# A change to a kernel

A Trainium2 kernel in raw Bass. Each change is traced through the code before it is run; then its result is given, and at the end why.

## The inputs

From the reference program:

~~~python
kernel_name = 'mk_vit_tower_postln_d1_tok_img768_r4_76e0e3'
~~~

The reference program's inputs, by name, type and shape:

~~~text
x: float32 [64, 3, 112, 112]
L0_tok_W: float32 [192, 768]
L0_attn_w_attn: float32 [192, 576]
L0_attn_b_attn: float32 [576]
L0_attn_w_proj: float32 [192, 192]
L0_attn_b_proj: float32 [192]
L0_attn_rel_emb: float32 [511, 16]
L0_ffn_Wg: float32 [8, 192]
L0_ffn_bg: float32 [8]
L0_ffn_Wqkv: float32 [576, 192]
L0_ffn_bqkv: float32 [576]
L0_ffn_Wproj: float32 [192, 192]
L0_ffn_bproj: float32 [192]
L0_ffn_A: float32 [8, 16, 192]
L0_ffn_ba: float32 [8, 16]
L0_ffn_Bm: float32 [8, 576, 16]
L0_ffn_bb: float32 [8, 576]
~~~

## The kernel

This version passes the check below. Parts that the changes do not touch are left out, as marked.

~~~python
from contextlib import ExitStack
import concourse.bass as bass
from concourse import mybir
F32 = mybir.dt.float32
BF16 = mybir.dt.bfloat16
U32 = mybir.dt.uint32
ALU = mybir.AluOpType
ACT = mybir.ActivationFunctionType
AX = mybir.AxisListType
S = 49
T = 2 * S
TILES = 32
TOK = TILES * T
NB = 128
BLOCKS = (TOK + NB - 1) // NB
E = 192
C = 96
H = 12
KX = 6
NE = 8
R = 16
ER = NE * R
PB = 64
PP = PB + S
TAIL = 64 + S + 1
RING = 6 * T
LEAD = 8
XS = 5
OS = 3
SCALE = 0.25
LORA_SCALE = 2.0
EPS = 1e-5
NEG = -1e30
POS = 4 * NB
V0 = 384
def first_token(b):
    return NB * b
def tokens(b):
    return min(NB, TOK - NB * b)
def last_tile(b):
    return (NB * b + tokens(b) - 1) // T
def first_use(b):
    return max(0, -(-(NB * b - T + 1) // T))
def block_of(t):
    return (T * t + T - 1) // NB
CHAINS = [(1, t) for t in range(LEAD)]
# ... lines 47 to 49 left out
SLOT1 = [CHAINS.index((1, t)) for t in range(TILES)]
SLOT2 = [CHAINS.index((2, t)) for t in range(TILES)]
def by_slot(slots):
    return lambda n: [b for b in range(BLOCKS) if slots[b] == n]
START = [SLOT1[first_use(b)] for b in range(BLOCKS)]
DONE1 = [SLOT1[last_tile(b)] + (b == BLOCKS - 1) for b in range(BLOCKS)]
DONE2 = [SLOT2[last_tile(b)] + (b == BLOCKS - 1) for b in range(BLOCKS)]
embeds = by_slot([n - 3 for n in START])
turns = by_slot([n - 2 for n in START])
out1 = by_slot([n + 2 for n in DONE1])
turns1 = by_slot([n + 3 for n in DONE1])
routers = by_slot([n + 4 for n in DONE1])
combines = by_slot([n + 4 for n in DONE1])
qk2s = by_slot([n + 6 for n in DONE1])
out2 = by_slot([n + 2 for n in DONE2])
FIRST = min(START) - 3
SLOTS = max(DONE2) + 3
def attention(n):
    return CHAINS[n] if 0 <= n < len(CHAINS) else (0, 0)
def pieces(b):
    slot, n = first_token(b) % RING, tokens(b)
    head = min(n, RING - slot)
    return [(slot, 0, head)] + ([(0, head, n - head)] if n > head else [])
def build(nc, x, tok_w, w1a_in, w1b_in, pos_in, const_in, p1_in, lora_in, w2_in, b2_in, p2_in, out):
    with ExitStack() as ctx:
        def sb(name, shape, dt=F32):
            return ctx.enter_context(nc.sbuf_tensor(name, shape, dt))
        def sem(name):
            return ctx.enter_context(nc.semaphore(name))
        ps = ctx.enter_context(nc.psum_tensor("ps", [128, 8, 512], F32))
# ... lines 80 to 89 left out
        w1a = sb("w1a", [128, 3 * E])
        w1b = sb("w1b", [128, 3 * E])
        p1 = sb("p1", [C + 1, 2, E])
        lora = sb("lora", [C + 1, 2, ER + NE])
        w2 = sb("w2", [C + 1 + NE, 2, 3 * E])
        b2 = sb("b2", [ER, 3 * E])
        p2 = sb("p2", [C + 1, 2, E])
        h = sb("h", [128, BLOCKS, E])
        ht0 = sb("ht0", [128, TOK])
        tail = sb("tail", [128, TOK])
        yt = sb("yt", [C + 1, 2, TOK])
        h1t = sb("h1t", [C + 1 + NE, 2, TOK])
        hwt = sb("hwt", [ER, TOK])
        class Layer:
            def __init__(self, n):
                self.q = sb(f"q{n}", [64, 3, RING])
                self.k = sb(f"k{n}", [64, 3, RING])
                self.kbd = [sb(f"kbd{n}_{u}", [64, 2, 3, T]) for u in range(2)]
                self.vbd = [sb(f"vbd{n}_{u}", [PP, 2, E]) for u in range(2)]
                self.res = [sb(f"res{n}_{u}", [128, E]) for u in range(2)]
                self.st = sb(f"st{n}", [128, 6])
                self.pad = sb(f"pad{n}", [1, 1])
                self.mv = sb(f"mv{n}", [128, BLOCKS, 2])
                self.lnv = sb(f"lnv{n}", [128, BLOCKS])
                self.rstd = sb(f"rstd{n}", [128, BLOCKS])
                self.shift = sb(f"shift{n}", [128, BLOCKS])
                self.qk_done = sem(f"qk_done{n}")
                self.qk_ready = sem(f"qk_ready{n}")
                self.kbd_ready = sem(f"kbd_ready{n}")
                self.v_done = sem(f"v_done{n}")
                self.v_ready = sem(f"v_ready{n}")
                self.proj_done = sem(f"proj_done{n}")
                self.res_ready = sem(f"res_ready{n}")
                self.st_ready = sem(f"st_ready{n}")
                self.mv_ready = sem(f"mv_ready{n}")
                self.lnv_ready = sem(f"lnv_ready{n}")
                self.rstd_ready = sem(f"rstd_ready{n}")
                self.shift_ready = sem(f"shift_ready{n}")
                self.ln_ready = sem(f"ln_ready{n}")
        L1 = Layer(1)
        L2 = Layer(2)
# ... lines 131 to 156 left out
        pv_done = sem("pv_done")
# ... lines 158 to 161 left out
        ht_ready = sem("ht_ready")
# ... lines 163 to 170 left out
        hwt_ready = sem("hwt_ready")
# ... lines 172 to 175 left out
        w1a_loaded = sem("w1a_loaded")
        w1b_loaded = sem("w1b_loaded")
        pos_loaded = [sem(f"pos_loaded{u}") for u in range(2)]
        p1_loaded = sem("p1_loaded")
        lora_loaded = sem("lora_loaded")
        w2_loaded = sem("w2_loaded")
        b2_loaded = sem("b2_loaded")
# ... lines 183 to 186 left out
        ones_ready = sem("ones_ready")
        zeros_ready = sem("zeros_ready")
        block = ctx.enter_context(nc.Block())
        @block.sync
        def _(sp):
            def load_x(b):
                sp.dma_start(xs[:, b % XS], x[b]).then_inc(x_loaded[b % XS], 16)
            for u in range(3):
                sp.dma_start(xs[:, 0, 2 * u:2 * u + 2], x[0, :, 2 * u:2 * u + 2]).then_inc(x0_loaded[u], 16)
            load_x(1)
            sp.dma_start(w1a[:], w1a_in).then_inc(w1a_loaded, 16)
            sp.dma_start(w1b[:], w1b_in).then_inc(w1b_loaded, 16)
            sp.dma_start(tail[64:128, 0:POS], pos_in[:, 0:POS]).then_inc(pos_loaded[0], 16)
            load_x(2)
            load_x(3)
            sp.dma_start(p1[:], p1_in).then_inc(p1_loaded, 16)
            sp.dma_start(tail[64:128, POS:TOK], pos_in[:, POS:TOK]).then_inc(pos_loaded[1], 16)
            sp.dma_start(lora[:], lora_in).then_inc(lora_loaded, 16)
            load_x(4)
            sp.dma_start(w2[:], w2_in).then_inc(w2_loaded, 16)
            sp.dma_start(b2[:], b2_in).then_inc(b2_loaded, 16)
            sp.dma_start(p2[:], p2_in).then_inc(p2_loaded, 16)
            for n in range(FIRST, SLOTS):
                for b in embeds(n):
                    if b + XS < BLOCKS:
                        sp.wait_ge(emb_done, b + 1)
                        load_x(b + XS)
                for b in out2(n):
                    k = tokens(b)
                    sp.wait_ge(L2.ln_ready, b + 1)
                    sp.dma_start(out[first_token(b):first_token(b) + k], o_sb[b % OS][0:k]
                                 ).then_inc(out_stored[b % OS], 16)
            for u in range(OS):
                sp.wait_ge(out_stored[u], 16 * len(range(u, BLOCKS, OS)))
        @block.gpsimd
        def _(pool):
            nc.gpsimd.memset(causal[:], 0.0).then_inc(pool_step, 1)
            pool.wait_ge(pool_step, 1)
            cz = causal[:].rearrange("p (h j) -> p h j", h=6)
            for p0 in (0, PB):
                nc.gpsimd.affine_select(out=cz[p0:p0 + 64], in_=cz[p0:p0 + 64], compare_op=ALU.is_ge, fill=NEG,
                                        base=0, pattern=[[0, 6], [-1, S]], channel_multiplier=1
                                        ).then_inc(pool_step, 1)
            pool.wait_ge(pool_step, 3)
            nc.gpsimd.memset(eps_col[:], EPS)
            pool.wait_ge(const_loaded, 16)
            nc.gpsimd.tensor_copy(ident2_bf[:], ident2).then_inc(masks_ready, 1)
            def block_diagonal(n):
                layer, t = attention(n)
                if not layer:
                    return
                L, slot_of = (L1, SLOT1) if layer == 1 else (L2, SLOT2)
                pool.wait_ge(L.qk_ready, block_of(t) + 1)
                if t >= 2:
                    pool.wait_ge(scores_done, slot_of[t - 2] + 1)
                at = T * t % RING
                for e in range(2):
                    last = nc.gpsimd.tensor_scalar(L.kbd[t % 2][:, e], L.k[:, :, at:at + T], kmask[:, e:e + 1], 1.0,
                                                   ALU.mult, ALU.mult)
                last.then_inc(L.kbd_ready, 1)
            def normalise(L, b, to):
                k = tokens(b)
                pool.wait_ge(L.rstd_ready, b + 1)
                nc.gpsimd.tensor_scalar(L.shift[0:k, b:b + 1], L.mv[0:k, b, 0:1], L.rstd[0:k, b:b + 1], -1.0,
                                        ALU.mult, ALU.mult).then_inc(L.shift_ready, 1)
                pool.wait_ge(L.shift_ready, b + 1)
                nc.gpsimd.tensor_scalar(to, L.res[b % 2][0:k], L.rstd[0:k, b:b + 1], L.shift[0:k, b:b + 1],
                                        ALU.mult, ALU.add).then_inc(L.ln_ready, 1)
            block_diagonal(0)
            block_diagonal(1)
            for n in range(SLOTS):
                for b in out1(n):
                    normalise(L1, b, h[0:tokens(b), b, :])
                for b in out2(n):
                    if b >= OS:
                        pool.wait_ge(out_stored[b % OS], 16 * (b // OS))
                    normalise(L2, b, o_sb[b % OS][0:tokens(b)])
                block_diagonal(n + 2)
        @block.tensor
        def _(pe):
            def embed(b, free):
                k = tokens(b)
                if free:
                    pe.wait_ge(*free)
                if b > 0:
                    pe.wait_ge(x_loaded[b % XS], 16 * ((b - 1) // XS + 1 if b % XS == 0 else b // XS + 1))
                for m in range(KX):
                    if b == 0 and m % 2 == 0:
                        pe.wait_ge(x0_loaded[m // 2], 16)
                        pe.wait_ge(tokw_loaded[m // 2], 16)
                    last = nc.tensor.matmul(ps[0:k, 5, 0:E], xs[:, b % XS, m, 0:k], tokw[:, m, :],
                                            start=(m == 0), stop=(m == KX - 1))
                last.then_inc(emb_done, 1)
                return h_ready, b + 1
            def transpose_h(b, free):
                k = tokens(b)
                if free:
                    pe.wait_ge(*free)
                pe.wait_ge(h_ready, b + 1)
                if b == 0:
                    pe.wait_ge(const_loaded, 16)
                nc.tensor.transpose(ps[:, 6, 0:k], h[0:k, b, 0:128], ident[0:k, 0:k])
                nc.tensor.transpose(ps[0:64, 6, 128:128 + k], h[0:k, b, 128:E], ident[0:k, 0:k]
                                    ).then_inc(htr_done, 1)
                return ht_ready, b + 1
            def project_qk1(b, free):
                k, lo = tokens(b), first_token(b)
                if free:
                    pe.wait_ge(*free)
                pe.wait_ge(ht_ready, b + 1)
                if b == 0:
                    pe.wait_ge(w1a_loaded, 16)
                    pe.wait_ge(w1b_loaded, 16)
                    pe.wait_ge(pos_loaded[0], 16)
                if lo + k > POS >= lo:
                    pe.wait_ge(pos_loaded[1], 16)
                for m in range(3):
                    nc.tensor.matmul(ps[:, 4, m * NB:m * NB + k], w1a[:, m * 128:(m + 1) * 128],
                                     ht0[:, lo:lo + k], start=True, stop=False)
                    last = nc.tensor.matmul(ps[:, 4, m * NB:m * NB + k], w1b[0:TAIL, m * 128:(m + 1) * 128],
                                            tail[0:TAIL, lo:lo + k], start=False, stop=True)
                last.then_inc(L1.qk_done, 1)
                return L1.qk_ready, b + 1
            def project_qk2(b, free):
                k, lo = tokens(b), first_token(b)
                if free:
                    pe.wait_ge(*free)
                pe.wait_ge(hwt_ready, b + 1)
                if b == 0:
                    pe.wait_ge(w2_loaded, 16)
                    pe.wait_ge(b2_loaded, 16)
                for m in range(3):
                    cols = slice(m * 128, (m + 1) * 128)
                    nc.tensor.matmul(ps[:, 4, m * NB:m * NB + k], w2[0:C, 1, cols], h1t[0:C, 1, lo:lo + k],
                                     start=True, stop=False)
                    nc.tensor.matmul(ps[:, 4, m * NB:m * NB + k], w2[:, 0, cols], h1t[:, 0, lo:lo + k],
                                     start=False, stop=False)
                    last = nc.tensor.matmul(ps[:, 4, m * NB:m * NB + k], b2[:, cols], hwt[:, lo:lo + k],
                                            start=False, stop=True)
                last.then_inc(L2.qk_done, 1)
                return L2.qk_ready, b + 1
            def scores(L, t, n):
# ... lines 329 to 338 left out
                for m in range(3):
                    for half in range(2):
                        for s in range(2):
                            last = nc.tensor.matmul(
                                ps[s * PB:s * PB + S, half, m * T:(m + 1) * T],
                                L.q[32 * half:32 * half + 32, m, at + s * S:at + (s + 1) * S],
                                L.kbd[t % 2][32 * half:32 * half + 32, :, m, s * S:(s + 1) * S],
                                start=(L is L2), stop=(L is L2 or m == 2))
                last.then_inc(scores_done, 1)
            def project_v(L, t, parts, free):
                if free:
                    pe.wait_ge(*free)
                for m, (src, w) in enumerate(parts):
                    for s in range(2):
                        for e in range(2):
                            last = nc.tensor.matmul(ps[e * PB:e * PB + S, 6, s * C:(s + 1) * C],
                                                    src[:, T * t + s * S:T * t + (s + 1) * S],
                                                    w[:, V0 + e * C:V0 + (e + 1) * C],
                                                    start=(m == 0 and s == 0),
                                                    stop=(m == len(parts) - 1 and s == 1))
                last.then_inc(L.v_done, 1)
                return L.v_ready, t + 1
            def transpose_probs(n):
                pf = probs[n % 2][:].rearrange("p h j -> p (h j)")
                if n > 0:
                    pe.wait_ge(yt_ready, n)
                pe.wait_ge(p_ready, n + 1)
                for half in range(2):
                    for g in range(3):
                        k = (3 * half + g) * 128
                        last = nc.tensor.transpose(ps[0:PP, 2 + half, g * PP:(g + 1) * PP], pf[:, k:k + PP],
                                                   ident[0:PP, 0:PP])
                    last.then_inc(ptr_done[half], 1)
            def weigh_values(L, t, n):
                pe.wait_ge(L.v_ready, t + 1)
                for half in range(2):
                    pe.wait_ge(pt_ready[half], n + 1)
                    for s in range(2):
                        for g in range(3):
                            last = nc.tensor.matmul(
                                ps[32 * g:32 * g + 32, 2, half * T + s * S:half * T + (s + 1) * S],
                                L.vbd[t % 2][:, s, 32 * (3 * half + g):32 * (3 * half + g) + 32],
                                pt[n % 2][:, 3 * half + g, s * PB:s * PB + S], start=True, stop=True)
                last.then_inc(pv_done, 1)
            def out_project(L, w, b, slot_of, free):
                k, lo = tokens(b), first_token(b)
                if free:
                    pe.wait_ge(*free)
                pe.wait_ge(yt_ready, slot_of[last_tile(b)] + 1)
                nc.tensor.matmul(ps[0:k, 5, 0:E], yt[0:C, 1, lo:lo + k], w[0:C, 1, :], start=True, stop=False)
                nc.tensor.matmul(ps[0:k, 5, 0:E], yt[:, 0, lo:lo + k], w[:, 0, :], start=False, stop=True
                                 ).then_inc(L.proj_done, 1)
                return L.res_ready, b + 1
            def transpose_h1(b, free):
                k = tokens(b)
                if free:
                    pe.wait_ge(*free)
                pe.wait_ge(L1.ln_ready, b + 1)
                for c in range(2):
                    last = nc.tensor.transpose(ps[0:C, 4, c * NB:c * NB + k], h[0:k, b, c * C:(c + 1) * C],
                                               ident[0:k, 0:k])
                last.then_inc(h1tr_done, 1)
                return h1t_ready, b + 1
            def route(b):
                k, lo = tokens(b), first_token(b)
                if b > 0:
                    pe.wait_ge(hwt_ready, b)
                pe.wait_ge(h1t_ready, b + 1)
                nc.tensor.matmul(ps[0:k, 7, 0:ER + NE], h1t[0:C, 1, lo:lo + k], lora[0:C, 1, :],
                                 start=True, stop=False)
                nc.tensor.matmul(ps[0:k, 7, 0:ER + NE], h1t[0:C + 1, 0, lo:lo + k], lora[:, 0, :],
                                 start=False, stop=True).then_inc(route_done, 1)
            def transpose_hw(b):
                k = tokens(b)
                pe.wait_ge(hw_ready, b + 1)
                nc.tensor.transpose(ps[0:1 + NE, 7, 128:128 + k], comb[0:k], ident[0:k, 0:k])
                nc.tensor.transpose(ps[0:ER, 7, 0:k], hw[0:k], ident[0:k, 0:k]).then_inc(hwtr_done, 1)
            values1 = [(ht0[:], w1a[:]), (tail[0:TAIL], w1b[0:TAIL])]
            values2 = [(h1t[0:C, 1, :], w2[0:C, 1, :]), (h1t[:, 0, :], w2[:, 0, :]), (hwt[:], b2[:])]
            bank4 = None
            bank5 = None
            bank6 = None
            for n in range(FIRST, SLOTS):
# ... lines 422 to 435 left out
                    bank5 = out_project(L2, p2, b, SLOT2, bank5)
                for b in turns(n):
                    bank6 = transpose_h(b, bank6)
                for b in turns1(n):
                    bank4 = transpose_h1(b, bank4)
                if before:
                    if n == 1:
                        pe.wait_ge(zeros_ready, 2)
                    transpose_probs(n - 1)
                for b in qk2s(n):
                    bank4 = project_qk2(b, bank4)
                if layer == 1:
                    bank6 = project_v(L1, t, values1, bank6)
                if layer == 2:
                    bank6 = project_v(L2, t, values2, bank6)
                for b in combines(n):
                    transpose_hw(b)
                if before == 1:
                    weigh_values(L1, u, n - 1)
                if before == 2:
                    weigh_values(L2, u, n - 1)
                for b in turns(n):
                    bank4 = project_qk1(b, bank4)
                for b in embeds(n):
                    bank5 = embed(b, bank5)
                for b in turns1(n):
                    if b == 0:
# ... lines 463 to 465 left out
        def _(act):
# ... lines 467 to 470 left out
            def take_h(b):
                k = tokens(b)
                act.wait_ge(emb_done, b + 1)
                nc.scalar.copy(h[0:k, b, :], ps[0:k, 5, 0:E]).then_inc(h_ready, 1)
            def take_ht(b):
                k, lo = tokens(b), first_token(b)
                act.wait_ge(htr_done, b + 1)
                nc.scalar.copy(ht0[:, lo:lo + k], ps[:, 6, 0:k])
                nc.scalar.copy(tail[0:64, lo:lo + k], ps[0:64, 6, 128:128 + k]).then_inc(ht_ready, 1)
            def take_qk(L, b, slot_of):
                act.wait_ge(L.qk_done, b + 1)
                gone = last_tile(b) - RING // T
                if gone >= 0:
                    act.wait_ge(scores_done, slot_of[gone] + 1)
                src = ps[:, 4, 0:3 * NB].rearrange("p (m n) -> p m n", m=3)
                for slot, at, k in pieces(b):
                    nc.scalar.copy(L.k[:, :, slot:slot + k], src[64:128, :, at:at + k])
                for slot, at, k in pieces(b):
                    last = nc.scalar.activation(L.q[:, :, slot:slot + k], src[0:64, :, at:at + k], ACT.Copy,
                                                scale=SCALE)
                last.then_inc(L.qk_ready, 1)
            def exponent(n):
                act.wait_ge(sub_ready, n + 1)
                p = probs[n % 2][:, :, 0:S]
                nc.scalar.activation(p, p, ACT.Exp).then_inc(exp_ready, 1)
            def take_v(L, t, slot_of):
                act.wait_ge(L.v_done, t + 1)
                if t >= 2:
                    act.wait_ge(pv_done, slot_of[t - 2] + 1)
                elif t == 0:
                    act.wait_ge(zeros_ready, 2)
                for e in range(2):
                    rows = slice(e * PB, e * PB + S)
                    last = nc.scalar.copy(
                        L.vbd[t % 2][rows].rearrange("p s (g e d) -> p s g e d", g=6, e=2)[:, :, :, e, :],
                        ps[rows, 6, 0:E].rearrange("p (s g d) -> p s g d", s=2, g=6))
                last.then_inc(L.v_ready, 1)
            def take_pt(n):
                if n >= 2:
                    act.wait_ge(pv_done, n - 1)
                for half in range(2):
                    act.wait_ge(ptr_done[half], n + 1)
                    nc.scalar.copy(pt[n % 2][:, 3 * half:3 * half + 3, :].rearrange("p g i -> p (g i)"),
                                   ps[0:PP, 2 + half, 0:3 * PP]).then_inc(pt_ready[half], 1)
            def take_y(n, t):
                act.wait_ge(pv_done, n + 1)
                nc.scalar.copy(yt[0:C, :, T * t:T * t + T],
                               ps[0:C, 2, 0:2 * T].rearrange("p (c t) -> p c t", c=2)).then_inc(yt_ready, 1)
            def take_h1(b):
                k, lo = tokens(b), first_token(b)
                act.wait_ge(h1tr_done, b + 1)
                nc.scalar.copy(h1t[0:C, :, lo:lo + k],
                               ps[0:C, 4, 0:2 * NB].rearrange("p (c t) -> p c t", c=2)[:, :, 0:k]
                               ).then_inc(h1t_ready, 1)
            def router_exp(b):
                k = tokens(b)
                act.wait_ge(nmax_ready, b + 1)
                nc.scalar.activation(ex[0:k], ps[0:k, 7, ER:ER + NE], ACT.Exp, bias=nmax[0:k, b:b + 1],
                                     accum_out=esum[0:k, 0:1]).then_inc(ex_ready, 1)
            def take_hw(b):
                k, lo = tokens(b), first_token(b)
                act.wait_ge(hwtr_done, b + 1)
                nc.scalar.copy(h1t[C:C + 1 + NE, 0, lo:lo + k], ps[0:1 + NE, 7, 128:128 + k])
                nc.scalar.copy(hwt[:, lo:lo + k], ps[0:ER, 7, 0:k]).then_inc(hwt_ready, 1)
            def inverse_deviation(L, b):
                k = tokens(b)
                act.wait_ge(L.mv_ready, b + 1)
                nc.scalar.activation(L.lnv[0:k, b:b + 1], L.mv[0:k, b, 1:2], ACT.Ln, bias=eps_col[0:k, 0:1]
                                     ).then_inc(L.lnv_ready, 1)
                act.wait_ge(L.lnv_ready, b + 1)
                nc.scalar.activation(L.rstd[0:k, b:b + 1], L.lnv[0:k, b:b + 1], ACT.Exp, scale=-0.5
                                     ).then_inc(L.rstd_ready, 1)
            for n in range(FIRST, SLOTS):
# ... lines 544 to 546 left out
                    router_exp(b)
                for b in turns(n):
                    take_ht(b)
                for b in turns1(n):
                    take_h1(b)
                if n == 0:
                    act.wait_ge(masks_ready, 1)
                if layer:
                    exponent(n)
                if before:
                    take_pt(n - 1)
                for b in out1(n):
                    inverse_deviation(L1, b)
                for b in out2(n):
                    inverse_deviation(L2, b)
                for b in qk2s(n):
                    take_qk(L2, b, SLOT2)
                if layer == 1:
                    take_v(L1, t, SLOT1)
                if layer == 2:
                    take_v(L2, t, SLOT2)
                for b in combines(n):
                    take_hw(b)
                if before:
                    take_y(n - 1, u)
                for b in turns(n):
                    take_qk(L1, b, SLOT1)
                for b in embeds(n):
                    take_h(b)
        @block.vector
        def _(dve):
            nc.vector.memset(probs[0][:], 0.0)
            for u in range(2):
                last = nc.vector.memset(L1.vbd[u][:], 0.0)
            last.then_inc(zeros_ready, 1)
            nc.vector.memset(probs[1][:], 0.0)
            nc.vector.memset(comb[:], 1.0)
            for u in range(2):
                last = nc.vector.memset(L2.vbd[u][:], 0.0)
            last.then_inc(zeros_ready, 1)
            nc.vector.memset(yt[C:C + 1, 0, :], 1.0)
            nc.vector.memset(h1t[C:C + 1 + NE, 0, :], 1.0).then_inc(ones_ready, 1)
            dve.wait_ge(zeros_ready, 2)
            dve.wait_ge(const_loaded, 16)
            score_view = ps[0:PP, 0:2, 0:6 * S].rearrange("p b (h j) -> p b h j", j=S)
            def probs_view(n):
                return probs[n % 2][:].rearrange("p (b h) j -> p b h j", b=2)[:, :, :, 0:S]
            def spread(a):
                return a[:].rearrange("p (b h) -> p b h", b=2)[:, :, :, None].to_broadcast([PP, 2, 6, S])
            def largest(n):
                dve.wait_ge(scores_done, n + 1)
                nc.vector.tensor_reduce(mx[:].rearrange("p (b h) -> p b h", b=2), score_view, AX.X, ALU.max
                                        ).then_inc(mx_ready, 1)
            def subtract(n):
                dve.wait_ge(mx_ready, n + 1)
                if n >= 2:
                    dve.wait_ge(ptr_done[1], n - 1)
                nc.vector.tensor_tensor(probs_view(n), score_view, spread(mx), ALU.subtract
                                        ).then_inc(sub_ready, 1)
            def sum_probs(n):
                dve.wait_ge(exp_ready, n + 1)
                nc.vector.tensor_reduce(psum[:].rearrange("p (b h) -> p b h", b=2), probs_view(n), AX.X, ALU.add
                                        ).then_inc(sum_ready, 1)
            def invert_sums(n):
                dve.wait_ge(sum_ready, n + 1)
                nc.vector.reciprocal(rsum[:], psum[:]).then_inc(rsum_ready, 1)
            def scale_probs(n):
                dve.wait_ge(rsum_ready, n + 1)
                nc.vector.tensor_tensor(probs_view(n), probs_view(n), spread(rsum), ALU.mult).then_inc(p_ready, 1)
            def add_residual(L, b):
                k = tokens(b)
                dve.wait_ge(L.proj_done, b + 1)
                if b >= 2:
                    dve.wait_ge(L.ln_ready, b - 1)
                nc.vector.tensor_tensor(L.res[b % 2][0:k], ps[0:k, 5, 0:E], h[0:k, b, :], ALU.add
                                        ).then_inc(L.res_ready, 1)
            def ln_stats(L, b):
                k = tokens(b)
                dve.wait_ge(L.res_ready, b + 1)
                nc.vector.bn_stats(L.st[0:k], L.res[b % 2][0:k]).then_inc(L.st_ready, 1)
            def ln_aggregate(L, b):
                k = tokens(b)
                dve.wait_ge(L.st_ready, b + 1)
                nc.vector.memset(L.pad[:], 0.0)
                nc.vector.bn_aggr(L.mv[0:k, b, :], L.st[0:k]).then_inc(L.mv_ready, 1)
            def router_max(b):
                k = tokens(b)
                dve.wait_ge(route_done, b + 1)
                nc.vector.tensor_reduce(nmax[0:k, b:b + 1], ps[0:k, 7, ER:ER + NE], AX.X, ALU.max,
                                        negate=True).then_inc(nmax_ready, 1)
            def combine(b):
                k = tokens(b)
                if b > 0:
                    dve.wait_ge(hwtr_done, b)
                dve.wait_ge(ex_ready, b + 1)
                nc.vector.reciprocal(resum[0:k], esum[0:k])
                nc.vector.max(top8[0:k], ex[0:k]).then_inc(router_step, 1)
                dve.wait_ge(router_step, 4 * b + 1)
                nc.vector.tensor_scalar(en[0:k], ex[0:k], resum[0:k, 0:1], LORA_SCALE, ALU.mult, ALU.mult)
                nc.vector.max_index(idx8[0:k], top8[0:k], ex[0:k]).then_inc(router_step, 1)
                dve.wait_ge(router_step, 4 * b + 2)
                nc.vector.scalar_tensor_tensor(out=pick0[0:k], in0=iota8[0:k], scalar=idx8[0:k, 0:1], in1=en[0:k],
                                               op0=ALU.is_equal, op1=ALU.mult)
                nc.vector.scalar_tensor_tensor(out=pick1[0:k], in0=iota8[0:k], scalar=idx8[0:k, 1:2], in1=en[0:k],
                                               op0=ALU.is_equal, op1=ALU.mult).then_inc(router_step, 1)
                dve.wait_ge(router_step, 4 * b + 3)
                nc.vector.tensor_tensor(comb[0:k, 1:1 + NE], pick0[0:k], pick1[0:k], ALU.add).then_inc(router_step, 1)
                dve.wait_ge(router_step, 4 * b + 4)
                nc.vector.tensor_tensor(
                    hw[0:k].rearrange("p (e r) -> p e r", e=NE),
                    ps[0:k, 7, 0:ER].rearrange("p (e r) -> p e r", e=NE),
                    comb[0:k, 1:1 + NE][:, :, None].to_broadcast([k, NE, R]), ALU.mult).then_inc(hw_ready, 1)
            for n in range(SLOTS):
# ... lines 660 to 670 left out
                    ln_stats(L1, b)
                for b in out2(n):
                    ln_stats(L2, b)
                for b in combines(n):
                    combine(b)
                for b in out1(n):
                    ln_aggregate(L1, b)
# ... lines 678 to 683 left out
_INS = ['x', 'L0_tok_W', 'L0_attn_w_attn', 'L0_attn_b_attn', 'L0_attn_w_proj', 'L0_attn_b_proj', 'L0_attn_rel_emb',
        'L0_ffn_Wg', 'L0_ffn_bg', 'L0_ffn_Wqkv', 'L0_ffn_bqkv', 'L0_ffn_Wproj', 'L0_ffn_bproj', 'L0_ffn_A',
        'L0_ffn_ba', 'L0_ffn_Bm', 'L0_ffn_bb']
_OUT = ((64, 49, 192), 'float32')
def kernel(**inputs):
# ... lines 689 to 693 left out
    def zeros(*shape):
        return _np.zeros(shape, _np.float32)
# ... lines 696 to 699 left out
    tokw = a['L0_tok_W'].T.reshape(KX, 128, E).transpose(1, 0, 2)
    qk = [[(6 * r + 2 * m + e) * 16 + d for r in range(2) for e in range(2) for d in range(16)] for m in range(3)]
    order = [part * E + col for m in range(3) for part in range(2) for col in qk[m]]
    order += [2 * E + (2 * g + e) * 16 + d for e in range(2) for g in range(6) for d in range(16)]
    is_k = [part for m in range(3) for part in range(2) for _ in range(64)]
    order = _np.array(order)
    k_cols = _np.flatnonzero(_np.array(is_k) == 1)
    wa = a['L0_attn_w_attn'][:, order]
    w1a = wa[0:128]
    w1b = zeros(128, 3 * E)
    w1b[0:64] = wa[128:E]
    w1b[65:64 + S, k_cols] = _np.tile(a['L0_attn_rel_emb'][0:S - 1], (1, len(k_cols) // 16))
    w1b[64 + S] = a['L0_attn_b_attn'][order]
    pos = zeros(64, TOK)
    pos[0:S] = _np.tile(_np.eye(S, dtype=_np.float32), (1, TOK // S))
# ... lines 715 to 717 left out
    const[:, 128:256] = _np.tile(_np.eye(64, dtype=_np.float32), (2, 2))
# ... lines 719 to 727 left out
    lora = zeros(C + 1, 2, ER + NE)
# ... lines 729 to 732 left out
    w2 = zeros(C + 1 + NE, 2, 3 * E)
    w2[0:C] = a['L0_ffn_Wqkv'].T[:, order].reshape(2, C, 3 * E).transpose(1, 0, 2)
    w2[C, 0] = a['L0_ffn_bqkv'][order]
    w2[C + 1:, 0] = a['L0_ffn_bb'][:, order]
    b2 = a['L0_ffn_Bm'].transpose(0, 2, 1).reshape(ER, 3 * E)[:, order]
    nc = _bacc.Bacc("TRN2", target_bir_lowering=False, num_devices=1)
    arrays, args = {}, []
    for name, laid in (('x', px), ('tokw', tokw), ('w1a', w1a), ('w1b', w1b), ('pos', pos), ('const', const),
# ... lines 741 to 743 left out
        args.append(nc.dram_tensor(f"in_{name}", laid.shape, _mybir.dt.from_np(laid.dtype),
                                   kind="ExternalInput").ap())
    args.append(nc.dram_tensor("out_0", (TOK, E), _mybir.dt.from_np(_np.dtype(_OUT[1])), kind="ExternalOutput").ap())
# ... lines 747 to 750 left out
~~~

## The check

Each version is built for the chip and then run in the instruction-level simulator with its race detector on. The run must end, and the outputs must be finite and agree with the reference within bounds. A version can fail by a data race, a semaphore race, a deadlock, NaN or inf, wrong values, a read of memory that it has not written, or a refusal by the build. The simulator fills memory that was never written with NaN and refuses most reads of bytes that still belong to an earlier tile. The race detector takes semaphore waits and drains, with what follows from them, as order. Queue order serves between TensorE's matmuls and transposes, except in the row-tile case below; on another engine it does not order a compute instruction's write after an earlier compute instruction's read, whatever the distance. It also counts as data races, when nothing orders them, two engines on one PSUM bank and 32-partition quadrant, reads included; two matmuls from different row tiles of one tiling mode into one bank and quadrant; and two Pool instructions in which different Q7 cores both read or both write the same 16 partitions, the cores being counted from each operand's start partition. A wait on an engine's compute instruction covers its earlier compute instructions. Most reads of SBUF or PSUM bytes last written under another tensor's name are refused, padding included.

## Change 1, to the kernel above

~~~diff
--- before.py
+++ after.py
@@ -22,11 +22,15 @@
 ER = NE * R
 PB = 64
 PP = PB + S
+HB = 3
+HB2 = 8
 TAIL = 64 + S + 1
 RING = 6 * T
 LEAD = 8
 XS = 5
 OS = 3
+VR = 6
+VB = 4
 SCALE = 0.25
 LORA_SCALE = 2.0
 EPS = 1e-5
@@ -54,16 +58,58 @@
 START = [SLOT1[first_use(b)] for b in range(BLOCKS)]
 DONE1 = [SLOT1[last_tile(b)] + (b == BLOCKS - 1) for b in range(BLOCKS)]
 DONE2 = [SLOT2[last_tile(b)] + (b == BLOCKS - 1) for b in range(BLOCKS)]
-embeds = by_slot([n - 3 for n in START])
-turns = by_slot([n - 2 for n in START])
+FIRST = -3
+SLOTS = max(DONE2) + 3
+WORK = {n: 0.0 for n in range(-9, SLOTS)}
+for n in range(len(CHAINS)):
+    WORK[n] += 4
+    WORK[n + 1] += 7
+for b in range(BLOCKS):
+    for n, work in ((DONE1[b] + 2, 4), (DONE1[b] + 3, 5), (DONE1[b] + 4, 2), (DONE2[b] + 2, 4)):
+        WORK[n] += work
+EMBED = [max(FIRST, n - 3) for n in START]
+QKV1 = [max(FIRST + 1, n - 2) for n in START]
+QKV2 = [max(DONE1[b] + 5, SLOT2[first_use(b)] - 2) for b in range(BLOCKS)]
+PRODUCTS = ((EMBED, 13), (QKV1, 14), (QKV2, 19))
+for slots, work in PRODUCTS:
+    for n in slots:
+        WORK[n] += work
+def window(slots, b):
+    if slots is EMBED:
+        first, last = max(FIRST, START[b] - 8, QKV1[b] - 4), max(FIRST, QKV1[b] - 1)
+    elif slots is QKV1:
+        first, last = max(FIRST + 1, START[b] - 5, EMBED[b] + 1), max(FIRST + 1, START[b] - 2)
+    else:
+        first, last = DONE1[b] + 5, max(DONE1[b] + 5, SLOT2[first_use(b)] - 2)
+    return max([first] + slots[b - 1:b]), min([last] + slots[b + 1:b + 2])
+for _ in range(40):
+    for slots, work in PRODUCTS:
+        for b in range(BLOCKS):
+            first, last = window(slots, b)
+            WORK[slots[b]] -= work
+            slots[b] = min(range(first, last + 1), key=lambda n: (WORK[n], abs(n - slots[b])))
+            WORK[slots[b]] += work
+embeds = by_slot(EMBED)
+turns = by_slot(QKV1)
 out1 = by_slot([n + 2 for n in DONE1])
 turns1 = by_slot([n + 3 for n in DONE1])
 routers = by_slot([n + 4 for n in DONE1])
-combines = by_slot([n + 4 for n in DONE1])
-qk2s = by_slot([n + 6 for n in DONE1])
+qkv2s = by_slot(QKV2)
 out2 = by_slot([n + 2 for n in DONE2])
-FIRST = min(START) - 3
-SLOTS = max(DONE2) + 3
+def moves(t):
+    found = []
+    for s in range(2):
+        at = 0
+        while at < S:
+            b, row = divmod(T * t + S * s + at, NB)
+            k = min(NB - row, S - at)
+            found.append((b, row, s, at, k))
+            at += k
+    return found
+def moved(t):
+    return 32 * sum(len(moves(u)) for u in range(t % VB, t + 1, VB))
+def tiles_from(n, slots):
+    return [t for t in range(TILES) if slots[block_of(t)] == n]
 def attention(n):
     return CHAINS[n] if 0 <= n < len(CHAINS) else (0, 0)
 def pieces(b):
@@ -95,17 +141,18 @@
         b2 = sb("b2", [ER, 3 * E])
         p2 = sb("p2", [C + 1, 2, E])
         h = sb("h", [128, BLOCKS, E])
-        ht0 = sb("ht0", [128, TOK])
+        ht0 = sb("ht0", [128, HB, NB])
         tail = sb("tail", [128, TOK])
         yt = sb("yt", [C + 1, 2, TOK])
-        h1t = sb("h1t", [C + 1 + NE, 2, TOK])
-        hwt = sb("hwt", [ER, TOK])
+        h1t = sb("h1t", [C + 1 + NE, 2, HB2, NB])
+        hwt = sb("hwt", [ER, HB2, NB])
         class Layer:
             def __init__(self, n):
                 self.q = sb(f"q{n}", [64, 3, RING])
                 self.k = sb(f"k{n}", [64, 3, RING])
                 self.kbd = [sb(f"kbd{n}_{u}", [64, 2, 3, T]) for u in range(2)]
-                self.vbd = [sb(f"vbd{n}_{u}", [PP, 2, E]) for u in range(2)]
+                self.vrow = [sb(f"vrow{n}_{u}", [128, E]) for u in range(VR)]
+                self.vbd = [sb(f"vbd{n}_{u}", [PP, 2, E]) for u in range(VB)]
                 self.res = [sb(f"res{n}_{u}", [128, E]) for u in range(2)]
                 self.st = sb(f"st{n}", [128, 6])
                 self.pad = sb(f"pad{n}", [1, 1])
@@ -117,7 +164,8 @@
                 self.qk_ready = sem(f"qk_ready{n}")
                 self.kbd_ready = sem(f"kbd_ready{n}")
                 self.v_done = sem(f"v_done{n}")
-                self.v_ready = sem(f"v_ready{n}")
+                self.v_rows = sem(f"v_rows{n}")
+                self.v_ready = [sem(f"v_ready{n}_{u}") for u in range(VB)]
                 self.proj_done = sem(f"proj_done{n}")
                 self.res_ready = sem(f"res_ready{n}")
                 self.st_ready = sem(f"st_ready{n}")
@@ -206,11 +254,25 @@
             sp.dma_start(w2[:], w2_in).then_inc(w2_loaded, 16)
             sp.dma_start(b2[:], b2_in).then_inc(b2_loaded, 16)
             sp.dma_start(p2[:], p2_in).then_inc(p2_loaded, 16)
+            def place_values(L, t, slot_of):
+                sp.wait_ge(L.v_rows, block_of(t) + 1)
+                if t >= VB:
+                    sp.wait_ge(pv_done, slot_of[t - VB] + 1)
+                for b, row, s, at, k in moves(t):
+                    for e in range(2):
+                        sp.dma_start(L.vbd[t % VB][e * PB + at:e * PB + at + k, s, e * C:(e + 1) * C],
+                                     L.vrow[b % VR][row:row + k, e * C:(e + 1) * C]).then_inc(L.v_ready[t % VB], 16)
             for n in range(FIRST, SLOTS):
                 for b in embeds(n):
                     if b + XS < BLOCKS:
                         sp.wait_ge(emb_done, b + 1)
                         load_x(b + XS)
+                if n == 0:
+                    sp.wait_ge(zeros_ready, 2)
+                for t in tiles_from(n - 1, QKV1):
+                    place_values(L1, t, SLOT1)
+                for t in tiles_from(n - 1, QKV2):
+                    place_values(L2, t, SLOT2)
                 for b in out2(n):
                     k = tokens(b)
                     sp.wait_ge(L2.ln_ready, b + 1)
@@ -293,16 +355,9 @@
                 k, lo = tokens(b), first_token(b)
                 if free:
                     pe.wait_ge(*free)
-                pe.wait_ge(ht_ready, b + 1)
-                if b == 0:
-                    pe.wait_ge(w1a_loaded, 16)
-                    pe.wait_ge(w1b_loaded, 16)
-                    pe.wait_ge(pos_loaded[0], 16)
-                if lo + k > POS >= lo:
-                    pe.wait_ge(pos_loaded[1], 16)
                 for m in range(3):
                     nc.tensor.matmul(ps[:, 4, m * NB:m * NB + k], w1a[:, m * 128:(m + 1) * 128],
-                                     ht0[:, lo:lo + k], start=True, stop=False)
+                                     ht0[:, b % HB, 0:k], start=True, stop=False)
                     last = nc.tensor.matmul(ps[:, 4, m * NB:m * NB + k], w1b[0:TAIL, m * 128:(m + 1) * 128],
                                             tail[0:TAIL, lo:lo + k], start=False, stop=True)
                 last.then_inc(L1.qk_done, 1)
@@ -311,17 +366,13 @@
                 k, lo = tokens(b), first_token(b)
                 if free:
                     pe.wait_ge(*free)
-                pe.wait_ge(hwt_ready, b + 1)
-                if b == 0:
-                    pe.wait_ge(w2_loaded, 16)
-                    pe.wait_ge(b2_loaded, 16)
                 for m in range(3):
                     cols = slice(m * 128, (m + 1) * 128)
-                    nc.tensor.matmul(ps[:, 4, m * NB:m * NB + k], w2[0:C, 1, cols], h1t[0:C, 1, lo:lo + k],
+                    nc.tensor.matmul(ps[:, 4, m * NB:m * NB + k], w2[0:C, 1, cols], h1t[0:C, 1, b % HB2, 0:k],
                                      start=True, stop=False)
-                    nc.tensor.matmul(ps[:, 4, m * NB:m * NB + k], w2[:, 0, cols], h1t[:, 0, lo:lo + k],
+                    nc.tensor.matmul(ps[:, 4, m * NB:m * NB + k], w2[:, 0, cols], h1t[:, 0, b % HB2, 0:k],
                                      start=False, stop=False)
-                    last = nc.tensor.matmul(ps[:, 4, m * NB:m * NB + k], b2[:, cols], hwt[:, lo:lo + k],
+                    last = nc.tensor.matmul(ps[:, 4, m * NB:m * NB + k], b2[:, cols], hwt[:, b % HB2, 0:k],
                                             start=False, stop=True)
                 last.then_inc(L2.qk_done, 1)
                 return L2.qk_ready, b + 1
@@ -345,19 +396,15 @@
                                 L.kbd[t % 2][32 * half:32 * half + 32, :, m, s * S:(s + 1) * S],
                                 start=(L is L2), stop=(L is L2 or m == 2))
                 last.then_inc(scores_done, 1)
-            def project_v(L, t, parts, free):
+            def project_v(L, b, parts, free):
+                k = tokens(b)
                 if free:
                     pe.wait_ge(*free)
                 for m, (src, w) in enumerate(parts):
-                    for s in range(2):
-                        for e in range(2):
-                            last = nc.tensor.matmul(ps[e * PB:e * PB + S, 6, s * C:(s + 1) * C],
-                                                    src[:, T * t + s * S:T * t + (s + 1) * S],
-                                                    w[:, V0 + e * C:V0 + (e + 1) * C],
-                                                    start=(m == 0 and s == 0),
-                                                    stop=(m == len(parts) - 1 and s == 1))
+                    last = nc.tensor.matmul(ps[0:k, 6, 0:E], src[:, 0:k], w[:, V0:V0 + E],
+                                            start=(m == 0), stop=(m == len(parts) - 1))
                 last.then_inc(L.v_done, 1)
-                return L.v_ready, t + 1
+                return L.v_rows, b + 1
             def transpose_probs(n):
                 pf = probs[n % 2][:].rearrange("p h j -> p (h j)")
                 if n > 0:
@@ -370,14 +417,15 @@
                                                    ident[0:PP, 0:PP])
                     last.then_inc(ptr_done[half], 1)
             def weigh_values(L, t, n):
-                pe.wait_ge(L.v_ready, t + 1)
+                pe.wait_ge(L.v_ready[t % VB], moved(t))
+                values = L.vbd[t % VB][:].rearrange("p s (e g d) -> p s e g d", e=2, g=6)
                 for half in range(2):
                     pe.wait_ge(pt_ready[half], n + 1)
                     for s in range(2):
                         for g in range(3):
                             last = nc.tensor.matmul(
                                 ps[32 * g:32 * g + 32, 2, half * T + s * S:half * T + (s + 1) * S],
-                                L.vbd[t % 2][:, s, 32 * (3 * half + g):32 * (3 * half + g) + 32],
+                                values[:, s, :, 3 * half + g, :],
                                 pt[n % 2][:, 3 * half + g, s * PB:s * PB + S], start=True, stop=True)
                 last.then_inc(pv_done, 1)
             def out_project(L, w, b, slot_of, free):
@@ -404,17 +452,21 @@
                 if b > 0:
                     pe.wait_ge(hwt_ready, b)
                 pe.wait_ge(h1t_ready, b + 1)
-                nc.tensor.matmul(ps[0:k, 7, 0:ER + NE], h1t[0:C, 1, lo:lo + k], lora[0:C, 1, :],
+                nc.tensor.matmul(ps[0:k, 7, 0:ER + NE], h1t[0:C, 1, b % HB2, 0:k], lora[0:C, 1, :],
                                  start=True, stop=False)
-                nc.tensor.matmul(ps[0:k, 7, 0:ER + NE], h1t[0:C + 1, 0, lo:lo + k], lora[:, 0, :],
+                nc.tensor.matmul(ps[0:k, 7, 0:ER + NE], h1t[0:C + 1, 0, b % HB2, 0:k], lora[:, 0, :],
                                  start=False, stop=True).then_inc(route_done, 1)
             def transpose_hw(b):
                 k = tokens(b)
                 pe.wait_ge(hw_ready, b + 1)
                 nc.tensor.transpose(ps[0:1 + NE, 7, 128:128 + k], comb[0:k], ident[0:k, 0:k])
                 nc.tensor.transpose(ps[0:ER, 7, 0:k], hw[0:k], ident[0:k, 0:k]).then_inc(hwtr_done, 1)
-            values1 = [(ht0[:], w1a[:]), (tail[0:TAIL], w1b[0:TAIL])]
-            values2 = [(h1t[0:C, 1, :], w2[0:C, 1, :]), (h1t[:, 0, :], w2[:, 0, :]), (hwt[:], b2[:])]
+            def values1(b):
+                lo = first_token(b)
+                return [(ht0[:, b % HB], w1a[:]), (tail[0:TAIL, lo:lo + tokens(b)], w1b[0:TAIL])]
+            def values2(b):
+                return [(h1t[0:C, 1, b % HB2], w2[0:C, 1, :]), (h1t[:, 0, b % HB2], w2[:, 0, :]),
+                        (hwt[:, b % HB2], b2[:])]
             bank4 = None
             bank5 = None
             bank6 = None
@@ -436,26 +488,35 @@
                     bank5 = out_project(L2, p2, b, SLOT2, bank5)
                 for b in turns(n):
                     bank6 = transpose_h(b, bank6)
-                for b in turns1(n):
-                    bank4 = transpose_h1(b, bank4)
                 if before:
                     if n == 1:
                         pe.wait_ge(zeros_ready, 2)
                     transpose_probs(n - 1)
-                for b in qk2s(n):
+                for b in turns1(n):
+                    bank4 = transpose_h1(b, bank4)
+                for b in qkv2s(n):
+                    pe.wait_ge(hwt_ready, b + 1)
+                    if b == 0:
+                        pe.wait_ge(w2_loaded, 16)
+                        pe.wait_ge(b2_loaded, 16)
+                    bank6 = project_v(L2, b, values2(b), bank6)
                     bank4 = project_qk2(b, bank4)
-                if layer == 1:
-                    bank6 = project_v(L1, t, values1, bank6)
-                if layer == 2:
-                    bank6 = project_v(L2, t, values2, bank6)
-                for b in combines(n):
-                    transpose_hw(b)
                 if before == 1:
                     weigh_values(L1, u, n - 1)
                 if before == 2:
                     weigh_values(L2, u, n - 1)
                 for b in turns(n):
+                    pe.wait_ge(ht_ready, b + 1)
+                    if b == 0:
+                        pe.wait_ge(w1a_loaded, 16)
+                        pe.wait_ge(w1b_loaded, 16)
+                        pe.wait_ge(pos_loaded[0], 16)
+                    if first_token(b) + tokens(b) > POS >= first_token(b):
+                        pe.wait_ge(pos_loaded[1], 16)
+                    bank6 = project_v(L1, b, values1(b), bank6)
                     bank4 = project_qk1(b, bank4)
+                for b in routers(n):
+                    transpose_hw(b)
                 for b in embeds(n):
                     bank5 = embed(b, bank5)
                 for b in turns1(n):
@@ -475,7 +536,9 @@
             def take_ht(b):
                 k, lo = tokens(b), first_token(b)
                 act.wait_ge(htr_done, b + 1)
-                nc.scalar.copy(ht0[:, lo:lo + k], ps[:, 6, 0:k])
+                if b >= HB:
+                    act.wait_ge(L1.qk_done, b - HB + 1)
+                nc.scalar.copy(ht0[:, b % HB, 0:k], ps[:, 6, 0:k])
                 nc.scalar.copy(tail[0:64, lo:lo + k], ps[0:64, 6, 128:128 + k]).then_inc(ht_ready, 1)
             def take_qk(L, b, slot_of):
                 act.wait_ge(L.qk_done, b + 1)
@@ -493,18 +556,12 @@
                 act.wait_ge(sub_ready, n + 1)
                 p = probs[n % 2][:, :, 0:S]
                 nc.scalar.activation(p, p, ACT.Exp).then_inc(exp_ready, 1)
-            def take_v(L, t, slot_of):
-                act.wait_ge(L.v_done, t + 1)
-                if t >= 2:
-                    act.wait_ge(pv_done, slot_of[t - 2] + 1)
-                elif t == 0:
-                    act.wait_ge(zeros_ready, 2)
-                for e in range(2):
-                    rows = slice(e * PB, e * PB + S)
-                    last = nc.scalar.copy(
-                        L.vbd[t % 2][rows].rearrange("p s (g e d) -> p s g e d", g=6, e=2)[:, :, :, e, :],
-                        ps[rows, 6, 0:E].rearrange("p (s g d) -> p s g d", s=2, g=6))
-                last.then_inc(L.v_ready, 1)
+            def take_v(L, b, slot_of):
+                k = tokens(b)
+                act.wait_ge(L.v_done, b + 1)
+                if b >= VR:
+                    act.wait_ge(pv_done, slot_of[last_tile(b - VR)] + 1)
+                nc.scalar.copy(L.vrow[b % VR][0:k], ps[0:k, 6, 0:E]).then_inc(L.v_rows, 1)
             def take_pt(n):
                 if n >= 2:
                     act.wait_ge(pv_done, n - 1)
@@ -519,7 +576,9 @@
             def take_h1(b):
                 k, lo = tokens(b), first_token(b)
                 act.wait_ge(h1tr_done, b + 1)
-                nc.scalar.copy(h1t[0:C, :, lo:lo + k],
+                if b >= HB2:
+                    act.wait_ge(L2.qk_done, b - HB2 + 1)
+                nc.scalar.copy(h1t[0:C, :, b % HB2, 0:k],
                                ps[0:C, 4, 0:2 * NB].rearrange("p (c t) -> p c t", c=2)[:, :, 0:k]
                                ).then_inc(h1t_ready, 1)
             def router_exp(b):
@@ -530,8 +589,8 @@
             def take_hw(b):
                 k, lo = tokens(b), first_token(b)
                 act.wait_ge(hwtr_done, b + 1)
-                nc.scalar.copy(h1t[C:C + 1 + NE, 0, lo:lo + k], ps[0:1 + NE, 7, 128:128 + k])
-                nc.scalar.copy(hwt[:, lo:lo + k], ps[0:ER, 7, 0:k]).then_inc(hwt_ready, 1)
+                nc.scalar.copy(h1t[C:C + 1 + NE, 0, b % HB2, 0:k], ps[0:1 + NE, 7, 128:128 + k])
+                nc.scalar.copy(hwt[:, b % HB2, 0:k], ps[0:ER, 7, 0:k]).then_inc(hwt_ready, 1)
             def inverse_deviation(L, b):
                 k = tokens(b)
                 act.wait_ge(L.mv_ready, b + 1)
@@ -547,45 +606,43 @@
                     router_exp(b)
                 for b in turns(n):
                     take_ht(b)
-                for b in turns1(n):
-                    take_h1(b)
                 if n == 0:
                     act.wait_ge(masks_ready, 1)
                 if layer:
                     exponent(n)
                 if before:
                     take_pt(n - 1)
+                for b in turns1(n):
+                    take_h1(b)
                 for b in out1(n):
                     inverse_deviation(L1, b)
                 for b in out2(n):
                     inverse_deviation(L2, b)
-                for b in qk2s(n):
+                for b in qkv2s(n):
+                    take_v(L2, b, SLOT2)
                     take_qk(L2, b, SLOT2)
-                if layer == 1:
-                    take_v(L1, t, SLOT1)
-                if layer == 2:
-                    take_v(L2, t, SLOT2)
-                for b in combines(n):
-                    take_hw(b)
                 if before:
                     take_y(n - 1, u)
                 for b in turns(n):
+                    take_v(L1, b, SLOT1)
                     take_qk(L1, b, SLOT1)
+                for b in routers(n):
+                    take_hw(b)
                 for b in embeds(n):
                     take_h(b)
         @block.vector
         def _(dve):
             nc.vector.memset(probs[0][:], 0.0)
-            for u in range(2):
+            for u in range(VB):
                 last = nc.vector.memset(L1.vbd[u][:], 0.0)
             last.then_inc(zeros_ready, 1)
             nc.vector.memset(probs[1][:], 0.0)
             nc.vector.memset(comb[:], 1.0)
-            for u in range(2):
+            for u in range(VB):
                 last = nc.vector.memset(L2.vbd[u][:], 0.0)
             last.then_inc(zeros_ready, 1)
             nc.vector.memset(yt[C:C + 1, 0, :], 1.0)
-            nc.vector.memset(h1t[C:C + 1 + NE, 0, :], 1.0).then_inc(ones_ready, 1)
+            nc.vector.memset(h1t[C:C + 1 + NE, 0], 1.0).then_inc(ones_ready, 1)
             dve.wait_ge(zeros_ready, 2)
             dve.wait_ge(const_loaded, 16)
             score_view = ps[0:PP, 0:2, 0:6 * S].rearrange("p b (h j) -> p b h j", j=S)
@@ -671,7 +728,7 @@
                     ln_stats(L1, b)
                 for b in out2(n):
                     ln_stats(L2, b)
-                for b in combines(n):
+                for b in routers(n):
                     combine(b)
                 for b in out1(n):
                     ln_aggregate(L1, b)
~~~

### Trace

1. Hunks in order.
- Constants `HB`, `HB2`, `VR`, `VB`.
- Scheduling: `FIRST = -3`, the `WORK` table, lists `EMBED`, `QKV1`, `QKV2`; helpers `moves`, `moved`, `tiles_from`.
- Buffers: `ht0`, `h1t`, `hwt` become rings of 3, 8 and 8 blocks; new `vrow` (6 per layer); `vbd` goes from 2 to 4 per layer.
- Semaphores: `v_rows` is new; `v_ready` becomes one per `vbd` slot.
- Sync: `place_values` copies `vrow` to `vbd` by DMA, with a `zeros_ready` wait at n == 0.
- Tensor: Q/K and V projections per block, bank 6 rows 0:k, waits moved to the loop; `weigh_values` uses a permuted view; `transpose_h1` and `transpose_hw` move.
- Scalar: `take_v` writes `vrow` and loses its `zeros_ready` wait; ring waits in `take_ht` and `take_h1`; reordering.
- Vector: memsets over `VB` buffers, and `routers` in place of `combines`.

2. Schedule at the start. TOK = 3136, BLOCKS = 25, last block 64 tokens. Lead tiles 0..7 hold slots 0..7. `first_use` for b = 0..6 is 0,1,2,3,5,6,7, so START is the same. Initially EMBED = -3,-2,-1,0,2,3,4 and QKV1 = -2,-1,0,1,3,4,5. For b = 0 the QKV1 window is first = max(-2, -5, EMBED+1 = -2) = -2 and last = max(-2, -2) = -2. Block 0 is pinned at slot -2 whatever WORK holds.

3. Does the optimiser move a block too early for the q/k ring? `take_qk` waits `scores_done` for tile `last_tile(b) - 6`. Block 6 ends at token 895, so last_tile = 9 and it needs tile 3 scored; its window starts at START-5 = 2, which would be too early. By hand, base WORK for slots 0..5 is 4, 11, 11, 15, 20, 22. The first EMBED pass moves b1 to -3 (13 against 14), b5 to 2 (24 against 29) and b6 to 3 (29 against 37 and 34). The QKV1 pass then has b4 pinned at 3, b5 at 4 (20 against 42), and b6 limited to 4..5, taking 5. The second pass repeats these choices. With EMBED[6] = 3, `EMBED[b] + 1` keeps block 6 at 4 or later, when slot 3 has been reached. No cycle here.

4. Rings of activations. `take_ht(b)` waits `L1.qk_done >= b-2`; `project_v` precedes `project_qk1` on the tensor queue, so both readers of `ht0[:, b % 3]` are covered. `take_h1(b)` waits `L2.qk_done >= b-7`, and `take_hw(b)` comes later on the same engine, so all three layer-2 operands are free. Could that wait block? DONE1[b]+3 lies about 12 slots past the latest QKV2[b-8], since the tiles differ by at least 11. It closes. The ones row C is memset in all eight slots, then rewritten from `comb` column 0, which stays 1.0.

5. `vrow` ring. `take_v(b)` waits `pv_done >= slot_of[last_tile(b-6)] + 1`. The DMAs that read the old rows signalled `v_ready`, the tensor engine waited for it, then raised `pv_done`. For L1 b = 6, last_tile(0) = 1, value 2, available by slot 4. For layer 2, `last_tile` advances at least 7 tiles over 6 blocks; with the two layers alternating after the lead (the CHAINS lines are left out) the needed slot precedes QKV2. Nothing printed opposes this.

6. Does sharing `v_ready[t % VB]` among several DMAs confuse counts? Each move issues two DMAs of 16; `moved(t)` is 32 times the moves of tiles t, t-4, and so on. Tile t's DMAs are issued only after `pv_done` of tile t-4, itself behind the wait for `moved(t-4)`. The wait is for the full total, and the Trainium skill's DMA page says only the full count means all data landed. Consistent.

7. Legality of `place_values`. Destination rows `e*64+at .. +k` and source rows `row .. row+k` take partitions from dim 0; k ≤ 49 is summed exactly by `moves`. Tile 1: tokens 98..146, s = 0 gives (block 0, row 98, 30 rows) and (block 1, row 0, 19 rows); block_of(1) = 1, and `v_rows >= 2` covers both. The weight columns V0 are ordered (e, g, d), so column half e goes to row half e, and the view `p s e g d` selects 2×16 columns, matching 32 output rows. Values agree. SBUF: `h1t` and `hwt` shrink by about 25 KB per partition together, `ht0` by 11 KB, against about 15 KB added.

8. Who writes `vbd` first? The vector engine zeroes it: `for u in range(VB): last = nc.vector.memset(L1.vbd[u][:], 0.0)` then `zeros_ready`. The old writer, `take_v`, waited `zeros_ready, 2` at t == 0; that wait is deleted. The new writer is the Sync DMA, guarded by `if n == 0: sp.wait_ge(zeros_ready, 2)`. Is the first placement at or after n == 0?

9. Running the Sync loop. n = -3: `tiles_from(-4, QKV1)` is empty. n = -2: `tiles_from(-3, QKV1)` is empty. n = -1: `tiles_from(-2, QKV1)` holds tiles whose `block_of` is 0, since QKV1[0] = -2. `block_of(0)` = 97 // 128 = 0, so the list is [0]; tile 1 belongs to block 1. `place_values(L1, 0, SLOT1)` runs at n = -1, one trip before the `zeros_ready` wait. It waits only `L1.v_rows >= 1` and skips the `pv_done` wait because 0 < VB. It then issues two DMAs into `L1.vbd[0]`, rows 0:49 with columns 0:96 and rows 64:113 with columns 96:192, s = 0; tile 0's second sequence (tokens 49..97, also block 0) adds two more.

10. Is there an indirect order from the memset to `v_rows`? `v_rows` 1 comes from `take_v(L1, 0)` on the scalar engine at n = -2, after `v_done` from `project_v`. That needs `ht_ready`, `h_ready`, `emb_done` and loads of x, tokw, w1a, w1b, pos and const: DMA, tensor and scalar work only. The printed tensor `zeros_ready` wait is at n == 1, and the scalar wait on `masks_ready` is at n == 0 and comes from Pool. The Pool prologue waits nothing of the vector engine. The preambles at lines 422-435 and 467-470 are partly left out, and no printed line in them carries a vector wait. No printed chain leads from the vector memset to this DMA. The vector engine itself waits on nothing from Sync before zeroing. So memset and DMA write the same SBUF bytes unordered; in practice the memsets probably land earlier, but the detector takes semaphores as order, not timing.

11. Remaining places, briefly. Tile 1 has QKV1[1] = -1, so it is placed at n = 0 after the wait; layer 2 comes far later. Bank 6 and bank 4 handoffs follow one order on tensor and scalar: L2 V, L2 Q/K, values, L1 V, L1 Q/K. A Sync stall on `pv_done` of tile t-4 holds only items needed at later tensor trips. No cycle found.

12. Weighing. One fault stands: tile 0's placement at n = -1 precedes the only Sync wait on the zeroing of `L1.vbd[0]`. It does not depend on the optimiser, because block 0's window is one slot wide. It is met at the start of the run, before any output. The forecast is a data race between the vector memset and the Sync DMA writes; only a left-out wait could close it.

Verdict before the run: it fails with a data race (chance of passing: 8 in 100).

### Result

The version was refused by the build.

~~~text
AssertionError: matmul: the stationary operand (lhsT) lowers to [[384, 113], [96, 2], [1, 16]], which must be a [K, M] pattern with exactly one free dimension (got 3 dims including the partition dim); slice or rearrange lhsT so its free dims merge (the compiler back end: "RHS AP can only have one free dimension")
  line 804, in kernel: build(nc, *args)
  line 327, in build: @block.tensor
  line 505, in _: weigh_values(L1, u, n - 1)
  line 426, in weigh_values: last = nc.tensor.matmul(
~~~

## Trying a fix

The build refuses the stationary operand of `weigh_values`. Row pitch 2 × 192 = 384, PP = 113 partitions, then e with step 96 and count 2 and d with step 1 and count 16: after a run of 16 the next starts at 96, so the free dims cannot merge. The change's line `values[:, s, :, 3 * half + g, :]` caused it; the old slice took 32 adjacent columns. No other printed stationary operand has this split. The repair stores `vbd` as (g, e, d) again; the placement DMA can scatter runs of 16, while splitting the matmul by e would need outputs that start at partition 16. Step 9 also found tile 0 placed at n = -1, ahead of the `zeros_ready` wait, so that wait moves one trip earlier.

~~~diff
--- before.py
+++ after.py
@@ -261,6 +261,9 @@
                 for b, row, s, at, k in moves(t):
                     for e in range(2):
-                        sp.dma_start(L.vbd[t % VB][e * PB + at:e * PB + at + k, s, e * C:(e + 1) * C],
-                                     L.vrow[b % VR][row:row + k, e * C:(e + 1) * C]).then_inc(L.v_ready[t % VB], 16)
+                        rows = slice(e * PB + at, e * PB + at + k)
+                        sp.dma_start(
+                            L.vbd[t % VB][rows].rearrange("p s (g e d) -> p s g e d", g=6, e=2)[:, s, :, e, :],
+                            L.vrow[b % VR][row:row + k, e * C:(e + 1) * C].rearrange("p (g d) -> p g d", g=6)
+                        ).then_inc(L.v_ready[t % VB], 16)
             for n in range(FIRST, SLOTS):
                 for b in embeds(n):
@@ -268,5 +271,5 @@
                         sp.wait_ge(emb_done, b + 1)
                         load_x(b + XS)
-                if n == 0:
+                if n == -1:
                     sp.wait_ge(zeros_ready, 2)
                 for t in tiles_from(n - 1, QKV1):
@@ -419,5 +422,4 @@
             def weigh_values(L, t, n):
                 pe.wait_ge(L.v_ready[t % VB], moved(t))
-                values = L.vbd[t % VB][:].rearrange("p s (e g d) -> p s e g d", e=2, g=6)
                 for half in range(2):
                     pe.wait_ge(pt_ready[half], n + 1)
@@ -426,5 +428,5 @@
                             last = nc.tensor.matmul(
                                 ps[32 * g:32 * g + 32, 2, half * T + s * S:half * T + (s + 1) * S],
-                                values[:, s, :, 3 * half + g, :],
+                                L.vbd[t % VB][:, s, 32 * (3 * half + g):32 * (3 * half + g) + 32],
                                 pt[n % 2][:, 3 * half + g, s * PB:s * PB + S], start=True, stop=True)
                 last.then_inc(pv_done, 1)
~~~

The stationary operand becomes 32 adjacent columns, and each DMA fills six runs of 16 inside one partition row, so the products and semaphore totals stay the same. The earlier wait orders every placement after the memsets, which wait on nothing. The main risk is a deadlock the refusal hid: Sync may stall on `pv_done` for a layer-2 slot while a layer-1 placement queues behind it, depending on the optimised schedule. Passing looks somewhat likelier than not. Chance of passing: 66 in 100.

The patched version passed the check.

The run confirms that 32 adjacent columns are accepted and that the order of placements and the schedule hold; it was not run on a chip. The patch cures the refusal. It gives up the contiguous copy of 96 elements per row: each row now lands as six runs of 16. The earlier wait also closes step 9's race, though no run tested that hunk alone; it could stand in `place_values` instead, for tile 0.

## Why change 1 failed

The rule that decides is in the message: lhsT may have one free dimension beside the partitions. Two dimensions merge only if the outer step equals the inner step times the inner count, and in the view `p s e g d` a fixed g leaves a gap between the two halves e. Before the change, `take_v` interleaved e on its way into `vbd`, which kept the operand contiguous.

The race of steps 8 to 10 rests on the rule that two writes to the same SBUF bytes from different queues need a semaphore between them. The `zeros_ready` wait in the old `take_v` supplied it.

The trace in hindsight. Step 7 went wrong. It noted that the view "selects 2×16 columns, matching 32 output rows" and closed on the values, checking the count but never the steps of the lhsT pattern. The slice that the change removed, plain and contiguous, marked a change in operand form.

The race of steps 8 to 10 was not reached, because the build refused the version first. Its reasoning stands on the printed lines, though a wait in the left-out ones could close the race, and the patched version has the wait one trip earlier. Whether the detector would have reported the race is not shown by a run.

Step 7's totals for space hold: per layer, six `vrow` of 768 bytes and two more `vbd` of 1536 bytes make 7680, so 15360 bytes for two layers. `ht0` falls by 11008 bytes, `h1t` and `hwt` together by 25344. Step 11's finding of no cycle through the Sync stalls agrees with the passing run, which keeps that schedule.

To carry over. When a change replaces a contiguous matmul lhsT slice with a rearranged view, write out each free dimension's step and count and check that they merge into one; a matching element count does not show it.
